# A change to a kernel

A Trainium2 kernel in raw Bass. Each change is traced through the code before it is run; then its result is given, and at the end why.

## The inputs

From the reference program:

~~~python
kernel_name = 'mk_conv_preact_d2_conv_nhwc768_r4_5d087d'
~~~

The reference program's inputs, by name, type and shape:

~~~text
x: float32 [16, 32, 32, 192]
L0_conv_w_qkv: float32 [576, 192]
L0_conv_b_qkv: float32 [576]
L0_conv_w_proj: float32 [192, 192]
L0_conv_b_proj: float32 [192]
L0_conv_rel_pos_h: float32 [63, 16]
L0_conv_rel_pos_w: float32 [63, 16]
L1_conv_registers: float32 [16, 192]
L1_conv_qkv_w: float32 [576, 192]
L1_conv_qkv_b: float32 [576]
L1_conv_out_w: float32 [192, 192]
L1_conv_out_b: float32 [192]
~~~

## The kernel

This version passes the check below. Parts that the changes do not touch are left out, as marked.

~~~python
import concourse.bass as bass
from concourse import mybir
from contextlib import ExitStack
B, H, W, C = 16, 32, 32, 192
S = H * W
NH, D = 12, 16
G, GH = 3, 4
TT = S // 128
CH = C // 2
REG = 16
KW = S + 32
WIN = 7
EPS = 1e-5
BIG = 60000.0
ROWS_MAX = (96, 112)
ROWS = 113
GC = GH * D
CG = C // 32
RELS = 4
QD, VAR, SLOTS = S // 4, 4, 3
PHASES = (2 * G, G)
UNITS = (2 * G * TT, G * (TT + 1))
STEPS = (UNITS[0] * 2, G * (2 + TT * GH))
ITEMS = (GH * 4 * 2, GH * TT)
HALF_UNITS = (6, 9)
SCORES, JOBS = (4, 3), 3
JOB_BANKS = ((4, 5, 7), (3, 4, 5))
TAIL = 3
RING = 2
def is_image(image, n):
    return isinstance(image, int) and image == n
def start_row(q):
    return min(max(q - WIN // 2, 0), H - WIN)
def key_rows(qt):
    return start_row(4 * qt), start_row(4 * qt + 3) + WIN
def query_rows(kt):
    seen = [q for q in range(H) if start_row(q) <= 4 * kt + 3 and start_row(q) + WIN > 4 * kt]
    return seen[0], seen[-1] + 1
def max_jobs(layer, image, part):
    return [("max", layer, image, part, n) for n in range(ITEMS[layer] + 1)]
def rel_jobs(image, g):
    return [("rel", 0, image, g, n) for n in range(RELS)]
def stat_jobs(layer, image):
    return [("stat", layer, image, 0, n) for n in range(2)]
MOVES = ("fill", "ask")
def fill(image, phase):
    return "fill", 0, image, phase, 0
def ask(image, phase):
    return "ask", 0, image, phase, 0
def cost(job):
    return {"rel": 4, "stat": 1, "max": (7, 5)[job[1]]}[job[0]]
def evenly(jobs, first, end):
    total, at, placed = sum(cost(job) for job in jobs), 0, []
    for job in jobs:
        placed.append((first + at * (end - first) // total, job))
        at += cost(job)
    return placed
def plan(steps, placed):
    after, jobs = [[] for _ in range(steps)], []
    for place, job in sorted(placed, key=lambda p: p[0]):
        if job[0] in MOVES:
            after[place].append((0, job, None))
            continue
        before = jobs[len(jobs) - JOBS] if len(jobs) >= JOBS else None
        after[place].append((len(jobs), job, before))
        jobs.append(job)
    return after
def in_turn(*jobs):
    return plan(len(jobs), list(enumerate(jobs)))
def last_job(after):
    jobs = [job for entries in after for _, job, _ in entries if job[0] not in MOVES]
    return jobs[-1] if jobs else None
def plan_l0(image, i1, n0):
    half = ITEMS[0] // 2
    placed = evenly(max_jobs(0, image, 2)[half:], 0, 10)
    placed += evenly(max_jobs(0, image, 3), 23, 41) + evenly(max_jobs(0, image, 4), 41, 59)
    placed += evenly(max_jobs(0, image, 5), 59, 76)
    placed += [(12 + n, job) for n, job in enumerate(rel_jobs(image, 2))]
    placed += [(16 * p - 33, ask(image, p)) for p in (3, 4, 5)] + [(16 * p - 32, fill(image, p)) for p in (3, 4, 5)]
    if i1 is not None:
        placed += evenly(max_jobs(1, i1, 0), 10, 23) + evenly(max_jobs(1, i1, 1), 77, 94)
    if n0 is not None:
        placed += [(40 + 10 * n, job) for n, job in enumerate(stat_jobs(0, n0))]
    return plan(STEPS[0], placed)
def plan_l1(image, i0, n0):
    last = [(65 + 5 * n, job) for n, job in enumerate(stat_jobs(1, i0) if i0 is not None else [])]
    if n0 is None:
        return plan(STEPS[1], evenly(max_jobs(1, image, 2), 5, 60) + last)
    placed = evenly(max_jobs(1, image, 2), 0, 25)
    placed += [(8 + n, job) for n, job in enumerate(rel_jobs(n0, 0))]
    placed += [(17 + n, job) for n, job in enumerate(rel_jobs(n0, 1))]
    placed += [(4, ask(n0, 0)), (5, ask(n0, 1)), (14, ask(n0, 2))]
    placed += [(11, fill(n0, 0)), (11, fill(n0, 1)), (20, fill(n0, 2))]
    placed += evenly(early_maxes(n0), 25, STEPS[1] - TAIL)
    return plan(STEPS[1], placed + last)
def early_maxes(image):
    return max_jobs(0, image, 0) + max_jobs(0, image, 1) + max_jobs(0, image, 2)[:ITEMS[0] // 2]
def first_phases(image, *more):
    return in_turn(*[ask(image, p) for p in range(SLOTS)], *rel_jobs(image, 0), fill(image, 0), fill(image, 1),
                   *rel_jobs(image, 1), fill(image, 2), *early_maxes(image), *more)
def block_stages(i0, i1, n0):
    if i1 is not None:
        yield "prep", 1, i1, []
    if i0 is not None:
        if n0 is not None:
            yield "stats", 0, n0, []
        yield "main", 0, i0, plan_l0(i0, i1, n0)
        yield "out", 0, i0, []
    else:
        yield "jobs", 1, i1, in_turn(*max_jobs(1, i1, 0), *max_jobs(1, i1, 1))
    if n0 is not None:
        yield "prep", 0, n0, []
    if i0 is not None:
        yield "stats", 1, i0, []
    if i1 is not None:
        yield "main", 1, i1, plan_l1(i1, i0, n0)
        yield "out", 1, i1, []
    else:
        yield "jobs", 0, n0, first_phases(n0, *stat_jobs(1, i0))
def before_loop():
    yield "stats", 0, 0, []
    yield "jobs", 0, 0, in_turn(*stat_jobs(0, 0))
    yield "prep", 0, 0, []
    yield "jobs", 0, 0, first_phases(0)
    yield from block_stages(0, None, 1)
def after_loop():
    yield from block_stages(B - 1, B - 2, None)
    yield from block_stages(None, B - 1, None)
def attention_kernel(nc, x, wqkv0, bqkv0, wo0, bo0, relh, relw, regs, wqkv1, bqkv1, wo1, bo1, out):
    F32, F16 = mybir.dt.float32, mybir.dt.float16
    ALU, ACT, AX = mybir.AluOpType, mybir.ActivationFunctionType, mybir.AxisListType
    WQKV, BQKV, WO, BO = (wqkv0, wqkv1), (bqkv0, bqkv1), (wo0, wo1), (bo0, bo1)
# ... lines 133 to 135 left out
    with ctx:
        def sb(name, shape, dt=F32):
            return ctx.enter_context(nc.sbuf_tensor(name, shape, dt))
        def sem(name):
            return ctx.enter_context(nc.semaphore(name))
        def sems(name):
            return [sem(f"{name}_l0"), sem(f"{name}_l1")]
        AR = sb("AR", [128, SLOTS, VAR, 2, GH, QD], F16)
        K0 = sb("K0", [128, NH, S], F16)
        A1, K1 = sb("A1", [128, NH, S], F16), sb("K1", [128, NH, KW], F16)
        queries = nc.dram_tensor("queries", (G, 2, D, 4, GH, QD), F16).ap()
        biases = nc.dram_tensor("biases", (G, 2, 32, 2, 4, GH, QD), F16).ap()
        mid = nc.dram_tensor("mid", (B, 128, TT, C), F32).ap()
        V = [sb(f"V{n}", [128, TT, NH, D + 1]) for n in range(2)]
# ... lines 150 to 152 left out
        xin = sb("xin", [128, TT, C])
        xres = sb("xres", [128, TT, C])
        xn = sb("xn", [128, 2, S])
        oraw = sb("oraw", [128, G, S])
        flat = oraw[:].rearrange("p g n -> p (g n)")
        HI = flat[:, 0:G * S // 2].bitcast(F16).rearrange("p (g n) -> p g n", g=G)
        LO = flat[:, G * S // 2:G * S].bitcast(F16).rearrange("p (g n) -> p g n", g=G)
        WT = [sb(f"WT{n}", [CH + 1, 2, 3 * C]) for n in range(2)]
        WOT = [sb(f"WOT{n}", [CH + 1, 2, C]) for n in range(2)]
        ident = sb("ident", [128, 128])
        gmat = sb("gmat", [CH, CH])
        Z = sb("Z", [128, 2, 2, 48, 4], F16)
        QA = sb("QA", [128, 2, GH, QD], F16)
# ... lines 166 to 175 left out
        negone = sb("negone", [CH, 2])
        mx = sb("mx", [128, ITEMS[0] // 2, 2])
        mxc = [sb("mxc0", [128, ITEMS[0] // 2]), sb("mxc1", [128, ITEMS[1]])]
        mrow = [sb("mrow0", [ITEMS[0] // 2, SLOTS, 128], F16), sb("mrow1", [ITEMS[1], G, 128], F16)]
        rcp = sb("rcp", [128, 2, 4, NH])
        wnat = flat[0:GC, 0:9 * C].rearrange("p (m c) -> p m c", m=9)
# ... lines 182 to 192 left out
        P = ctx.enter_context(nc.psum_tensor("P", [128, 8, 512], F32))
        def banks(a, n, rows=128):
            return P[0:rows, a:a + n, :].rearrange("p b n -> p (b n)")
# ... lines 196 to 198 left out
        stat_used = sems("stat_used")
        nb_done = sems("nb_done")
        xT_done = sems("xT_done")
        xn_act, xn_dve = sems("xn_act"), sems("xn_dve")
        qk_done = sems("qk_done")
        hi_done, lo_done = sems("hi_done"), sems("lo_done")
        v_done = sems("v_done")
        vc_done = sems("vc_done")
        q_in = [sem(f"q_in_set{k}") for k in range(2)]
        k_in = [[sem(f"k_in_l{m}_set{k}") for k in range(2)] for m in range(2)]
        rel_done, relhi_done, rello_done = sem("rel_done"), sem("relhi_done"), sem("rello_done")
        queries_out = [sem(f"queries_out_set{k}") for k in range(2)]
        biases_out = [sem(f"biases_out{g}") for g in range(G)]
        qa_in = [sem(f"qa_in{g}") for g in range(G)]
        ar_in = [sem(f"ar_in{p}") for p in range(PHASES[0])]
        ones_done, ones_again = sems("ones_done"), sem("ones_again")
        mid_out, mid_in = sem("mid_out"), sem("mid_in")
        smax_done = sems("smax_done")
        smax_used = sems("smax_used")
        comb_done = sem("comb_done")
        mrow_in = [[sem(f"mrow_in{p}_l{n}") for p in range(PHASES[n])] for n in range(2)]
# ... lines 220 to 224 left out
        rcp_done = sems("rcp_done")
        on_done = sems("on_done")
        ob_done = sems("ob_done")
        obc_done = sems("obc_done")
        y_done = sems("y_done")
        res_done = sems("res_done")
        out_in = sem("out_in")
        PER_ITEMS = [PHASES[n] * (ITEMS[n] + 1) for n in range(2)]
        PER_Q, PER_K, PER_QA, PER_AR = 12 * 16, 12 * 16, 4 * 16, 6 * 16
        PER_QUERIES, PER_BIASES = (8 * 16, 16 * 16), 4 * 16
        PER_MROW = (VAR * 16, 16)
        SUM_STEPS, POOL_STEPS = 3 * TT - 2, 3 * TT - 2 + 5
        ROWS_IN = (8 + NH - 1 + 12) * 16
        w_in = sems("w_in")
        tab_in = sem("tab_in")
        scratch_zero = sem("scratch_zero")
        consts_done = sem("consts_done")
        rows_done = sem("rows_done")
        rows_in = sem("rows_in")
# ... lines 244 to 255 left out
        def qk_cols(t, k):
            return t[:, 0:2 * C].rearrange("p (g k c) -> p g k c", g=G, k=2)[:, :, k, :]
        def run_stages(eng, stage):
            for s in before_loop():
                stage(*s)
            with eng.Fori(1, B - 1) as i:
                for s in block_stages(i, i - 1, i + 1):
                    stage(*s)
            for s in after_loop():
                stage(*s)
        def consumed(job):
            kind, layer, image, part, n = job
            if kind == "rel":
                return rello_done, (image * G + part) * RELS + n + 1
            if kind == "stat":
                return stat_used[layer], image * 2 + n + 1
            return smax_used[layer], image * PER_ITEMS[layer] + part * (ITEMS[layer] + 1) + n + 1
        def rel_view(bank, n, operand):
            table, part = n // 2, 8 * (n % 2)
            t = operand[:, table, :, :].rearrange("p h (l w) -> p h l w", w=16)
            if table == 0:
                return bank.rearrange("p (l h w) -> p h l w", l=8, h=GH), t[:, :, part:part + 8, :]
            return bank.rearrange("p (w h l) -> p h l w", w=8, h=GH), t[:, :, :, part:part + 8]
        def rows_to_operands(queue, L, im, part, copies, done, take_wait=None):
            def wait(ready, groups):
                queue.wait_ge(ready[L], im * G + groups)
                if take_wait:
                    take_wait((hi_done, lo_done).index(ready) + (0 if groups == 1 else 2))
            for k, (lo, hi) in enumerate(((0, 1), (1, G))):
                for n, (dst, r, src) in enumerate(copies):
                    if n == 0:
                        wait(hi_done, hi)
                    elif src is LO and copies[n - 1][2] is HI:
                        wait(lo_done, hi)
                    for j in range(GH):
                        row = part * GC + D * j
                        queue.dma_start(dst[r:r + D, GH * lo + j:GH * hi:GH, 0:S],
                                        src[row:row + D, lo:hi, :]).then_inc(done[k], 16)
        def blocked(t):
            return t.rearrange("p (v l w) -> p l v w", v=2, w=16)
        def as_image(t):
            return t.rearrange("p (l v w) -> p l v w", v=2, w=16)
        @block.sync
        def _(sp):
            sp.dma_start(xin[:], x_t[0]).then_inc(xin_in, 16)
            for n in range(2):
                if n:
# ... lines 303 to 311 left out
                if n == 0:
                    for k, t in enumerate((relh, relw)):
                        for copy in range(8):
                            sp.dma_start(rtab[:, k, copy * D:(copy + 1) * D], t).then_inc(tab_in, 16)
# ... lines 316 to 318 left out
            def static_rows():
# ... lines 320 to 326 left out
                    sp.dma_start(A1[r:r + 32, :, :],
                                 mask[:, n:n + 1, :].broadcast_to((32, NH, S))).then_inc(rows_in, 16)
                for h in range(NH):
                    sp.dma_start(K1[112:113, h, :], ones).then_inc(rows_in if h < NH - 1 else out_in, 16)
                sp.wait_ge(regkv_done, 1)
                for r, src in ((0, rhi), (16, rlo), (32, rhi)):
                    for j in range(GH):
                        sp.dma_start(K1[r:r + D, j:NH:GH, S:KW], src[D * j:D * j + D, :, :]).then_inc(rows_in, 16)
            def query_blocks(im, g):
                sp.wait_ge(queries_out[min(g, 1)], (im + 1) * PER_QUERIES[min(g, 1)])
                for a in range(4):
                    sp.dma_start(QA[32 * a:32 * a + 32, g % 2, :, :],
                                 queries[g, :, :, a, :, :].rearrange("s d h n -> (s d) h n")).then_inc(qa_in[g], 16)
            def biases_away(im, g):
                for s, (t, ready) in enumerate(((relhi, relhi_done), (rello, rello_done))):
                    sp.wait_ge(ready, (im * G + g + 1) * RELS)
                    for table in range(2):
                        sp.dma_start(biases[g, table, :, s].rearrange("k a h n -> k a (h n)"),
                                     t[:, table, :, :]).then_inc(biases_out[g], 16)
            def fill_slot(im, p):
                g, half = p // 2, p % 2
                if p >= SLOTS:
                    sp.wait_ge(st_done[0], im * STEPS[0] + (p - SLOTS + 1) * STEPS[0] // PHASES[0])
                else:
                    sp.wait_ge(biases_out[g], (im + 1) * PER_BIASES)
                for table in range(2):
                    for b in range(2):
                        rows_ = biases[g, table, D * b:D * b + D, :, 2 * half:2 * half + 2, :, :]
                        rows_ = rows_.rearrange("k s a h n -> (k s) (a h n)")
                        same = slice(2 * b, 2 * b + 2) if table == 0 else slice(b, VAR, 2)
                        sp.dma_start(AR[32 * table:32 * table + 32, p % SLOTS, same, :, :, :],
                                     rows_.unsqueeze(1).broadcast_to((32, 2, 2 * GH * QD))).then_inc(ar_in[p], 16)
            def operands_out(im):
                for k, (lo, hi) in enumerate(((0, 1), (1, G))):
                    if k:
                        query_blocks(im, 0)
                    for s, (t, ready) in enumerate(((HI, hi_done), (LO, lo_done))):
                        sp.wait_ge(ready[0], im * G + hi)
                        for g in range(lo, hi):
                            for j in range(GH):
                                sp.dma_start(queries[g, s, :, :, j, :],
                                             t[D * j:D * j + D, g, :].rearrange("d (a n) -> d a n", a=4)
                                             ).then_inc(queries_out[k], 16)
            def moves(job):
                what, layer, image, part, n = job
                if what == "fill":
                    fill_slot(image, part)
                    if part == 2:
                        query_blocks(image, 2)
                if what == "rel" and n == RELS - 1:
                    biases_away(image, part)
                if what == "max" and n == ITEMS[layer]:
                    sp.wait_ge(*consumed(job))
                    if layer == 0:
                        for v in range(VAR):
                            sp.dma_start(AR[96:97, part % SLOTS, v, :, :, :],
                                         mrow[0][:, part % SLOTS, :]).then_inc(mrow_in[0][part], 16)
                    else:
                        sp.dma_start(A1[ROWS_MAX[1]:ROWS_MAX[1] + 1, GH * part:GH * part + GH, :],
                                     mrow[1][:, part, :]).then_inc(mrow_in[1][part], 16)
            def stage(kind, L, im, after):
                if kind == "prep":
                    if L == 0:
                        filled = im * PER_AR
                        for p in range(0 if is_image(im, 0) else PHASES[0]):
                            sp.wait_ge(ar_in[p], filled)
                        operands_out(im)
                        query_blocks(im, 1)
                    else:
                        rows_to_operands(sp, L, im, 0, ((A1, 0, HI), (A1, 16, HI), (A1, 32, LO)), q_in)
                    if L == 0 and is_image(im, 0):
                        static_rows()
                if kind == "main" and L == 0 and not is_image(im, B - 1):
                    if not is_image(im, 0):
                        sp.wait_ge(out_in, im * 16)
                    sp.dma_start(xin[:], x_t[im + 1]).then_inc(xin_in, 16)
                if kind == "main" and L == 1:
                    seen = min(im + 3, B) if isinstance(im, int) else im + 3
                    moved, stored = seen * 4, im * 16 + 16
                    sp.wait_ge(xT_done[0], moved)
                    sp.wait_ge(nb_done[0], seen)
                    sp.wait_ge(out_in, stored)
                    sp.wait_ge(mid_out, stored)
                    sp.dma_start(xin[:], mid[im]).then_inc(mid_in, 16)
                for step, entries in enumerate(after):
                    if kind == "main" and L == 0 and step == STEPS[0] // G:
                        if is_image(im, 0):
                            sp.wait_ge(rows_in, ROWS_IN)
                            sp.wait_ge(out_in, 16)
                        else:
                            moved, stored = im * 4, im * 16
                            sp.wait_ge(xT_done[1], moved)
                            sp.wait_ge(nb_done[1], im)
                            sp.wait_ge(mid_out, stored)
                        sp.dma_start(xres[:], x_t[im]).then_inc(xres_in, 16)
                    for _, job, _ in entries:
                        moves(job)
                if kind == "out" and L == 0:
                    sp.wait_ge(res_done[0], im * 4 + 4)
                    sp.dma_start(mid[im], xres[:]).then_inc(mid_out, 16)
                if kind == "out" and L == 1:
                    sp.wait_ge(res_done[1], im * 4 + 4)
                    sp.dma_start(out_t[im], xin[:]).then_inc(out_in, 16)
            run_stages(sp, stage)
            sp.wait_ge(out_in, 16 * B + 16)
        @block.gpsimd
        def _(pool):
            step = [0]
            def chained(ins):
                step[0] += 1
                ins.then_inc(pool_chain, 1)
                pool.wait_ge(pool_chain, step[0])
# ... lines 439 to 441 left out
            chained(nc.gpsimd.memset(ident[:], 0.0))
            chained(nc.gpsimd.affine_select(out=ident[:], in_=ident[:], compare_op=ALU.not_equal, fill=1.0,
                                            base=0, pattern=[[-1, 128]], channel_multiplier=1))
            chained(nc.gpsimd.memset(flip, 0.0))
            chained(nc.gpsimd.affine_select(out=flip, in_=flip, compare_op=ALU.not_equal, fill=1.0,
                                            base=-62, pattern=[[1, 63]], channel_multiplier=1))
            chained(nc.gpsimd.memset(gmat[:], 1.0 / (CG * S)))
            gv = gmat[:].rearrange("p (a b) -> p a b", b=CG)
            chained(nc.gpsimd.affine_select(out=gv, in_=gv, compare_op=ALU.is_ge, fill=0.0, base=0,
                                            pattern=[[-CG, CH // CG], [0, CG]], channel_multiplier=1))
            chained(nc.gpsimd.affine_select(out=gv, in_=gv, compare_op=ALU.is_ge, fill=0.0, base=CG - 1,
                                            pattern=[[CG, CH // CG], [0, CG]], channel_multiplier=-1))
            nc.gpsimd.memset(onecol[:], 1.0)
# ... lines 455 to 459 left out
            def static_rows():
# ... lines 461 to 468 left out
                R = WIN // 2
                for n in range(2):
                    chained(nc.gpsimd.memset(mask[:, n, :], 0.0))
                    m = mask[:, n, :].rearrange("p (a b) -> p a b", b=W)
                    def select(lo, hi, base, step_q, cm):
                        sub = m[:, lo:hi, :] if n == 0 else m[:, :, lo:hi]
                        pat = [[step_q, hi - lo], [0, W]] if n == 0 else [[0, H], [step_q, hi - lo]]
                        chained(nc.gpsimd.affine_select(out=sub, in_=sub, compare_op=ALU.is_ge, fill=-BIG,
                                                        base=base, pattern=pat, channel_multiplier=cm))
# ... lines 478 to 483 left out
            def take_wait(n=4):
                nc.gpsimd.tensor_tensor(scratch[:, n:n + 1], negone[:, 0:1], negone[:, 1:2], ALU.mult)
            def statistics(L, im):
                tt, step = nc.gpsimd.tensor_tensor, [0]
                def counted(ins):
                    step[0] += 1
                    ins.then_inc(pool_steps[L], 1)
                def wait_steps():
                    pool.wait_ge(pool_steps[L], im * POOL_STEPS + step[0])
# ... lines 493 to 517 left out
                wait_steps()
                tt(nrm[:, 3, :], nrm[:, 3, :], negone[:], ALU.mult).then_inc(nb_done[L], 1)
                assert step[0] == POOL_STEPS
            def stage(kind, L, im, after):
                if kind == "stats":
                    statistics(L, im)
                    if L == 0 and is_image(im, 0):
                        static_rows()
                if kind == "prep":
                    copies = (((K0, 64, HI), (K0, 80, HI), (K0, 97, LO)), ((K1, 0, HI), (K1, 32, HI), (K1, 16, LO)))
                    rows_to_operands(pool, L, im, 1, copies[L], k_in[L], take_wait)
                again = kind == "jobs" and any(job[0] == "rel" for e in after for _, job, _ in e)
                if again or kind == "out" and (L == 0 or not (isinstance(im, int) and im + 2 >= B)):
                    g, image = (1, im) if again else (2, im) if L == 0 else (1, im + 2)
                    pool.wait_ge(biases_out[g], (image + 1) * PER_BIASES)
                    take_wait()
                    done, count = (ones_again, im + 1) if again else (ones_done[L], im + 1)
                    nc.gpsimd.memset(xn[CH:CH + 1, 1, :], 1.0).then_inc(done, 1)
                    pool.wait_ge(done, count)
            run_stages(pool, stage)
        @block.scalar
        def _(act):
            def copy(out_, in_, scale=1.0):
                return nc.scalar.activation(out_, in_, ACT.Copy, scale=scale)
            for n in range(2):
                act.wait_ge(w_in[n], 16 * 6)
                kb = qk_cols(WT[n][CH:CH + 1, 1, :], 1)
                copy(kb, kb, D ** -0.5).then_inc(kb_done, 1)
                for t in range(24):
                    m, c = t // 2, t % 2
                    act.wait_ge(tr_done, 24 * n + t + 1)
                    if m < 6:
                        dst = qk_cols(WT[n][0:CH, c, :], m // G)[:, m % G, :]
                    elif m < 9:
                        dst = WT[n][0:CH, c, m * GC:(m + 1) * GC]
                    else:
                        dst = WOT[n][0:CH, c, (m - 9) * GC:(m - 8) * GC]
                    copy(dst, P[0:CH, t % 4, 0:GC], D ** -0.5 if m // G == 1 else 1.0).then_inc(wt_done, 1)
            prepared = []
            def rows_moved():
                while prepared:
                    pl, pi = prepared.pop()
                    for k in range(2):
                        if pl == 0:
                            act.wait_ge(queries_out[k], (pi + 1) * PER_QUERIES[k])
                        else:
                            act.wait_ge(q_in[k], (pi + 1) * PER_Q)
                        act.wait_ge(k_in[pl][k], (pi + 1) * PER_K)
            def stage(kind, L, im, after):
                if kind == "prep":
                    act.wait_ge(nb_done[L], im + 1)
                    for half in range(2):
                        act.wait_ge(xT_done[L], im * 4 + 2 * half + 1)
                        dst, src = xn[0:CH, 0, 512 * half:512 * half + 512], P[0:CH, half, :]
                        if L == 0:
                            dst, src = blocked(dst), as_image(src)
                        nc.scalar.activation(dst, src, ACT.Identity, bias=nrm[:, 3, 0:1],
                                             scale=nrm[:, 2, 0:1]).then_inc(xn_act[L], 1)
                    for m, b in enumerate((6, 4, 0)):
                        act.wait_ge(qk_done[L], im * G + m + 1)
                        copy(HI[:, m, :], banks(b, 2)).then_inc(hi_done[L], 1)
                    for n, b in enumerate((2, 3, 6, 7)):
                        act.wait_ge(v_done[L], im * 4 + n + 1)
                        copy(V[L][:, 2 * n:2 * n + 2, :, 0:D],
                             P[:, b, 0:2 * C].rearrange("p (t h d) -> p t h d", t=2, h=NH)).then_inc(vc_done[L], 1)
                    prepared.append((L, im))
                if kind == "jobs":
                    for entries in after:
                        high_parts(entries, L)
                    rows_moved()
                if kind == "main" and L == 0:
                    for step in range(STEPS[0]):
                        u, j = step // 2, 2 * (step % 2)
                        if j == 0 and u >= RING:
                            act.wait_ge(pv_done[0], im * UNITS[0] + u - RING + 1)
                        act.wait_ge(st_done[0], im * STEPS[0] + step + 1)
                        b = 2 * (step % 2)
                        nc.scalar.activation(probs[:, u % RING, j:j + 2, :], P[:, b:b + 2, :],
                                             ACT.Exp).then_inc(p_done[0], 1)
                        high_parts(after[step], L)
                        if j and u and u % TT == 0:
                            phase_out(im, u // TT - 1)
                    phase_out(im, PHASES[0] - 1)
                if kind == "main" and L == 1:
                    step = 0
                    for g in range(G):
                        for u in range(TT + 1):
                            full = g * (TT + 1) + u
                            if full >= RING:
                                act.wait_ge(pv_done[1], im * UNITS[1] + full - RING + 1)
                            for j in range(GH if u else 2):
                                act.wait_ge(st_done[1], im * STEPS[1] + step + 1)
                                n = W * (query_rows(u - 1)[1] - query_rows(u - 1)[0]) if u else 512
                                nc.scalar.activation(probs[:, full % RING, j, 0:n], P[:, step % SCORES[1], 0:n],
                                                     ACT.Exp).then_inc(p_done[1], 1)
                                high_parts(after[step], L)
                                step += 1
                            if u == HALF_UNITS[0] + 1:
                                local_out(im, g, 0)
                            if u == 0 and g:
                                local_out(im, g - 1, 1)
                    local_out(im, G - 1, 1)
                if kind == "out":
                    for half in range(2):
                        act.wait_ge(ob_done[L], im * 2 + half + 1)
                        copy(xn[0:CH, :, half * 512:(half + 1) * 512],
                             P[0:CH, 2 * half:2 * half + 2, :]).then_inc(obc_done[L], 1)
            def high_parts(entries, L):
                for at, job, _ in entries:
                    if job[0] == "ask":
                        ask_queries(job[2], job[3])
                    if job[0] == "rel":
                        act.wait_ge(rel_done, consumed(job)[1])
                        src, dst = rel_view(P[:, JOB_BANKS[L][at % JOBS], :], job[4], relhi)
                        copy(dst, src).then_inc(relhi_done, 1)
            def ask_queries(im, p):
                g, half = p // 2, p % 2
                act.wait_ge(queries_out[min(g, 1)], (im + 1) * PER_QUERIES[min(g, 1)])
                src = queries[g, :, :, 2 * half:2 * half + 2, :, :].rearrange("s d a h n -> (s d) (a h n)")
                for r, rows_ in ((64, 2 * D), (97, D)):
                    act.dma_start(AR[r:r + rows_, p % SLOTS, :, :, :, :],
                                  src[0:rows_, :].unsqueeze(1).broadcast_to((rows_, VAR, 2 * GH * QD))
                                  ).then_inc(ar_in[p], 16)
            def phase_out(im, p):
                half = p % 2
                rows_moved()
                act.wait_ge(pv_done[0], im * UNITS[0] + TT * (p + 1))
                copy(as_image(oraw[:, p // 2, half * 512:(half + 1) * 512]),
                     blocked(P[:, 6, :])).then_inc(o_done[0], 1)
            def local_out(im, g, half):
                rows_moved()
                act.wait_ge(pv_done[1], im * UNITS[1] + g * (TT + 1) + HALF_UNITS[half])
                copy(oraw[:, g, half * 512:(half + 1) * 512], P[:, 6 + half, :]).then_inc(o_done[1], 1)
            run_stages(act, stage)
        @block.vector
        def _(dve):
            V_ = nc.vector
# ... lines 655 to 715 left out
            def stage(kind, L, im, after):
                if kind == "prep":
                    dve.wait_ge(nb_done[L], im + 1)
                    for half in range(2):
                        dve.wait_ge(xT_done[L], im * 4 + 2 * half + 2)
                        dst, src = xn[0:CH, 1, 512 * half:512 * half + 512], P[0:CH, 2 + half, :]
                        if L == 0:
                            dst, src = blocked(dst), as_image(src)
                        V_.tensor_scalar(dst, src, nrm[:, 2, 1:2], nrm[:, 3, 1:2],
                                         ALU.mult, ALU.add).then_inc(xn_dve[L], 1)
                    for m, b in enumerate((6, 4, 0)):
                        dve.wait_ge(hi_done[L], im * G + m + 1)
                        V_.tensor_tensor(LO[:, m, :], banks(b, 2), HI[:, m, :],
                                         ALU.subtract).then_inc(lo_done[L], 1)
                for entries in after:
                    low_parts(entries, L)
                if kind == "out":
                    dve.wait_ge(pv_done[L], im * UNITS[L] + UNITS[L])
                    for q in range(2):
                        dve.wait_ge(ot_done[L], im * TT + 4 * q + 4)
                        src = P[:, 4 * q:4 * q + 4, 0:NH * 32].rearrange("p t (h r) -> p t h r", r=32)
                        V_.reciprocal(rcp[:, q, :, :], src[:, :, :, D]).then_inc(rcp_done[L], 1)
                        dve.wait_ge(rcp_done[L], im * 2 + q + 1)
                        V_.tensor_tensor(onorm[:, 4 * q:4 * q + 4, :].rearrange("p t (h d) -> p t h d", h=NH),
                                         src[:, :, :, 0:D],
                                         rcp[:, q, :, :].unsqueeze(3).broadcast_to((128, 4, NH, D)),
                                         ALU.mult).then_inc(on_done[L], 1)
                    acc = xres if L == 0 else xin
                    if L == 0:
                        dve.wait_ge(xres_in, im * 16 + 16)
                    else:
                        dve.wait_ge(mid_in, im * 16 + 16)
                    for b in range(4):
                        dve.wait_ge(y_done[L], im * 4 + b + 1)
                        y = P[:, 4 + b, 0:2 * C].rearrange("p (t c) -> p t c", t=2)
                        V_.tensor_tensor(acc[:, 2 * b:2 * b + 2, :], y, acc[:, 2 * b:2 * b + 2, :],
                                         ALU.add).then_inc(res_done[L], 1)
            run_stages(dve, stage)
        @block.tensor
        def _(pe):
            mm = nc.tensor.matmul
            def chunks(out_, lhs, rhs):
                mm(out_, lhs(CH, 0), rhs(CH, 0), start=True, stop=False)
                return mm(out_, lhs(CH + 1, 1), rhs(CH + 1, 1), start=False, stop=True)
# ... lines 760 to 784 left out
            def project(L, im):
# ... lines 786 to 790 left out
                for half in range(2):
                    for c in range(2):
                        for t in range(4):
                            last = nc.tensor.transpose(P[0:CH, 2 * c + half, 128 * t:128 * t + 128],
                                                       src[:, 4 * half + t, c * CH:(c + 1) * CH], ident[:])
                        last.then_inc(xT_done[L], 1)
                y_read()
                if L == 1 and not is_image(im, 0):
# ... lines 799 to 817 left out
            def y_read():
                while unread_y:
                    yl, yi = unread_y.pop()
                    pe.wait_ge(res_done[yl], yi * 4 + 4)
            def banks_read(k):
                for ql, qi in unread_qkv:
                    if k == 0:
                        pe.wait_ge(lo_done[ql], qi * G + G)
                    else:
                        pe.wait_ge(vc_done[ql], qi * 4 + 2 * k)
                if k == 2:
                    unread_qkv.clear()
            def run_job(bank, job, before):
# ... lines 831 to 846 left out
                if what == "rel":
                    if n == 0:
                        pe.wait_ge(qa_in[part], (image + 1) * PER_QA)
                        if part:
                            pe.wait_ge(biases_out[part - 1], (image + 1) * PER_BIASES)
                    q = QA[:, part % 2, :, :].rearrange("p h (l w) -> p h l w", w=16)
                    table = n // 2
# ... lines 854 to 861 left out
                if n == 0 and layer == 0:
                    if part in (0, 2):
                        pe.wait_ge(k_in[0][part // 2], (image + 1) * PER_K)
                    if is_image(image, 0):
                        pe.wait_ge(rows_in, ROWS_IN)
                        pe.wait_ge(out_in, 16)
                    pe.wait_ge(ar_in[part], (image + 1) * PER_AR)
                if n == 0 and layer == 1 and part < 2:
# ... lines 870 to 893 left out
            def run_jobs(entries, L):
                for at, job, before in entries:
                    if job[0] not in MOVES:
                        banks_read(2)
                        run_job(P[:, JOB_BANKS[L][at % JOBS], :], job, before)
            def jobs_read(after):
                job = last_job(after)
                if job:
                    pe.wait_ge(*consumed(job))
            def attend_global(im, after):
                y_read()
                def use(u):
                    p, kt = u // TT, u % TT
                    pe.wait_ge(p_done[0], im * STEPS[0] + 2 * u + 2)
                    if u == 0:
                        banks_read(2)
                    elif kt == 0:
                        pe.wait_ge(o_done[0], im * PHASES[0] + p)
                    for j in range(GH):
                        last = mm(P[32 * j:32 * j + D + 1, 6, :], V[0][:, kt, GH * (p // 2) + j, :],
                                  probs[:, u % RING, j, :], start=(kt == 0), stop=(kt == TT - 1))
                    last.then_inc(pv_done[0], 1)
                for u in range(UNITS[0]):
# ... lines 917 to 919 left out
                    if u == 2 * TT - 1:
                        pe.wait_ge(biases_out[2], (im + 1) * PER_BIASES)
                    for k in range(2):
                        step = 2 * u + k
                        if step >= 2:
                            pe.wait_ge(p_done[0], im * STEPS[0] + step - 1)
                        if step < 2:
                            banks_read(step)
# ... lines 928 to 937 left out
            def attend_local(im, after):
                y_read()
                ends, step = [], 0
                def use(full):
                    g, u = full // (TT + 1), full % (TT + 1)
                    pe.wait_ge(p_done[1], im * STEPS[1] + ends[full])
                    slot = full % RING
                    if full == 0:
# ... lines 946 to 961 left out
                for full in range(UNITS[1]):
# ... lines 963 to 965 left out
                    for j in range(GH if u else 2):
                        if step >= SCORES[1]:
                            pe.wait_ge(p_done[1], im * STEPS[1] + step - SCORES[1] + 1)
                        if step < 2:
                            banks_read(step)
# ... lines 971 to 975 left out
                        else:
                            lo, hi = (W * r for r in query_rows(u - 1))
                            last = mm(bank[:, 0:hi - lo], K1[0:ROWS, h, 128 * (u - 1):128 * u],
                                      A1[0:ROWS, h, lo:hi], start=True, stop=True)
                        last.then_inc(st_done[1], 1)
                        run_jobs(after[step], 1)
# ... lines 982 to 986 left out
                jobs_read(after)
            def deliver(L, im):
                for t in range(TT):
                    if t % 4 == 0:
                        pe.wait_ge(o_done[L], im * 6 + 5 + t // 4)
                    for g in range(G):
                        last = nc.tensor.transpose(P[:, t, 128 * g:128 * g + 128],
                                                   oraw[:, g, 128 * t:128 * t + 128], ident[:])
                    last.then_inc(ot_done[L], 1)
                for q in range(2):
                    pe.wait_ge(on_done[L], im * 2 + q + 1)
                    for t in range(4 * q, 4 * q + 4):
                        for c in range(2):
                            last = nc.tensor.transpose(P[0:CH, 2 * q + c, 128 * (t % 4):128 * (t % 4) + 128],
                                                       onorm[:, t, c * CH:(c + 1) * CH], ident[:])
                    last.then_inc(ob_done[L], 1)
                if L == 0 or not (isinstance(im, int) and im + 2 >= B):
                    pe.wait_ge(ones_done[L], im + 1)
                for b in range(4):
                    pe.wait_ge(obc_done[L], im * 2 + b // 2 + 1)
                    for t in (2 * b, 2 * b + 1):
                        last = chunks(P[:, 4 + b, (t % 2) * C:(t % 2 + 1) * C],
                                      lambda k, s: xn[0:k, s, 128 * t:128 * t + 128],
                                      lambda k, s: WOT[L][0:k, s, :])
                    last.then_inc(y_done[L], 1)
                if L == 0:
                    unread_y.append((L, im))
            def stage(kind, L, im, after):
                if kind == "prep":
                    project(L, im)
                if kind == "jobs":
                    y_read()
                    for k in range(3 if unread_qkv else 0):
                        banks_read(k)
                    for entries in after:
                        run_jobs(entries, L)
                    jobs_read(after)
                    if any(job[0] == "rel" for entries in after for _, job, _ in entries):
                        again[0] += 1
                        pe.wait_ge(ones_again, again[0])
                if kind == "main" and L == 0:
                    attend_global(im, after)
                if kind == "main" and L == 1:
                    attend_local(im, after)
                if kind == "out":
                    deliver(L, im)
            run_stages(pe, stage)
_INS = ["x", "L0_conv_w_qkv", "L0_conv_b_qkv", "L0_conv_w_proj", "L0_conv_b_proj", "L0_conv_rel_pos_h",
        "L0_conv_rel_pos_w", "L1_conv_registers", "L1_conv_qkv_w", "L1_conv_qkv_b", "L1_conv_out_w",
        "L1_conv_out_b"]
def kernel(**inputs):
# ... lines 1038 to 1043 left out
    for name in _INS:
        a = _np.ascontiguousarray(inputs[name])
        arrays[f"in_{name}_dram"] = a
        args.append(nc.dram_tensor(f"in_{name}_dram", a.shape, _mybir.dt.from_np(a.dtype), kind="ExternalInput").ap())
    out = nc.dram_tensor("out_0_dram", (B, H, W, C), _mybir.dt.float32, kind="ExternalOutput").ap()
# ... lines 1049 to 1052 left out
~~~

## The check

Each version is built for the chip and then run in the instruction-level simulator with its race detector on. The run must end, and the outputs must be finite and agree with the reference within bounds. A version can fail by a data race, a semaphore race, a deadlock, NaN or inf, wrong values, a read of memory that it has not written, or a refusal by the build. The simulator fills memory that was never written with NaN and refuses most reads of bytes that still belong to an earlier tile.

## Change 1, to the kernel above

~~~diff
--- before.py
+++ after.py
@@ -27,6 +27,7 @@
 JOB_BANKS = ((4, 5, 7), (3, 4, 5))
 TAIL = 3
 RING = 2
+EARLY = 0
 def is_image(image, n):
     return isinstance(image, int) and image == n
 def start_row(q):
@@ -71,14 +72,13 @@
     jobs = [job for entries in after for _, job, _ in entries if job[0] not in MOVES]
     return jobs[-1] if jobs else None
 def plan_l0(image, i1, n0):
-    half = ITEMS[0] // 2
-    placed = evenly(max_jobs(0, image, 2)[half:], 0, 10)
-    placed += evenly(max_jobs(0, image, 3), 23, 41) + evenly(max_jobs(0, image, 4), 41, 59)
-    placed += evenly(max_jobs(0, image, 5), 59, 76)
-    placed += [(12 + n, job) for n, job in enumerate(rel_jobs(image, 2))]
+    placed = evenly(max_jobs(0, image, 2)[EARLY:], 0, 20)
+    placed += evenly(max_jobs(0, image, 3), 27, 45) + evenly(max_jobs(0, image, 4), 45, 61)
+    placed += evenly(max_jobs(0, image, 5), 61, 77)
+    placed += [(8 + n, job) for n, job in enumerate(rel_jobs(image, 2))]
     placed += [(16 * p - 33, ask(image, p)) for p in (3, 4, 5)] + [(16 * p - 32, fill(image, p)) for p in (3, 4, 5)]
     if i1 is not None:
-        placed += evenly(max_jobs(1, i1, 0), 10, 23) + evenly(max_jobs(1, i1, 1), 77, 94)
+        placed += evenly(max_jobs(1, i1, 0), 13, 32) + evenly(max_jobs(1, i1, 1), 77, 94)
     if n0 is not None:
         placed += [(40 + 10 * n, job) for n, job in enumerate(stat_jobs(0, n0))]
     return plan(STEPS[0], placed)
@@ -87,14 +87,14 @@
     if n0 is None:
         return plan(STEPS[1], evenly(max_jobs(1, image, 2), 5, 60) + last)
     placed = evenly(max_jobs(1, image, 2), 0, 25)
-    placed += [(8 + n, job) for n, job in enumerate(rel_jobs(n0, 0))]
-    placed += [(17 + n, job) for n, job in enumerate(rel_jobs(n0, 1))]
-    placed += [(4, ask(n0, 0)), (5, ask(n0, 1)), (14, ask(n0, 2))]
-    placed += [(11, fill(n0, 0)), (11, fill(n0, 1)), (20, fill(n0, 2))]
+    placed += [(2 + n, job) for n, job in enumerate(rel_jobs(n0, 0))]
+    placed += [(0, ask(n0, 0)), (5, fill(n0, 0)), (6, ask(n0, 1)), (6, fill(n0, 1))]
+    placed += [(24 + n, job) for n, job in enumerate(rel_jobs(n0, 1))]
+    placed += [(28, ask(n0, 2)), (28, fill(n0, 2))]
     placed += evenly(early_maxes(n0), 25, STEPS[1] - TAIL)
     return plan(STEPS[1], placed + last)
 def early_maxes(image):
-    return max_jobs(0, image, 0) + max_jobs(0, image, 1) + max_jobs(0, image, 2)[:ITEMS[0] // 2]
+    return max_jobs(0, image, 0) + max_jobs(0, image, 1) + max_jobs(0, image, 2)[:EARLY]
 def first_phases(image, *more):
     return in_turn(*[ask(image, p) for p in range(SLOTS)], *rel_jobs(image, 0), fill(image, 0), fill(image, 1),
                    *rel_jobs(image, 1), fill(image, 2), *early_maxes(image), *more)
@@ -207,7 +207,7 @@
         q_in = [sem(f"q_in_set{k}") for k in range(2)]
         k_in = [[sem(f"k_in_l{m}_set{k}") for k in range(2)] for m in range(2)]
         rel_done, relhi_done, rello_done = sem("rel_done"), sem("relhi_done"), sem("rello_done")
-        queries_out = [sem(f"queries_out_set{k}") for k in range(2)]
+        queries_out = [sem(f"queries_out{g}") for g in range(G)]
         biases_out = [sem(f"biases_out{g}") for g in range(G)]
         qa_in = [sem(f"qa_in{g}") for g in range(G)]
         ar_in = [sem(f"ar_in{p}") for p in range(PHASES[0])]
@@ -231,7 +231,7 @@
         out_in = sem("out_in")
         PER_ITEMS = [PHASES[n] * (ITEMS[n] + 1) for n in range(2)]
         PER_Q, PER_K, PER_QA, PER_AR = 12 * 16, 12 * 16, 4 * 16, 6 * 16
-        PER_QUERIES, PER_BIASES = (8 * 16, 16 * 16), 4 * 16
+        PER_QUERIES, PER_BIASES = 8 * 16, 4 * 16
         PER_MROW = (VAR * 16, 16)
         SUM_STEPS, POOL_STEPS = 3 * TT - 2, 3 * TT - 2 + 5
         ROWS_IN = (8 + NH - 1 + 12) * 16
@@ -333,7 +333,7 @@
                     for j in range(GH):
                         sp.dma_start(K1[r:r + D, j:NH:GH, S:KW], src[D * j:D * j + D, :, :]).then_inc(rows_in, 16)
             def query_blocks(im, g):
-                sp.wait_ge(queries_out[min(g, 1)], (im + 1) * PER_QUERIES[min(g, 1)])
+                sp.wait_ge(queries_out[g], (im + 1) * PER_QUERIES)
                 for a in range(4):
                     sp.dma_start(QA[32 * a:32 * a + 32, g % 2, :, :],
                                  queries[g, :, :, a, :, :].rearrange("s d h n -> (s d) h n")).then_inc(qa_in[g], 16)
@@ -357,22 +357,21 @@
                         sp.dma_start(AR[32 * table:32 * table + 32, p % SLOTS, same, :, :, :],
                                      rows_.unsqueeze(1).broadcast_to((32, 2, 2 * GH * QD))).then_inc(ar_in[p], 16)
             def operands_out(im):
-                for k, (lo, hi) in enumerate(((0, 1), (1, G))):
-                    if k:
+                for g in range(G):
+                    if g == 1:
                         query_blocks(im, 0)
                     for s, (t, ready) in enumerate(((HI, hi_done), (LO, lo_done))):
-                        sp.wait_ge(ready[0], im * G + hi)
-                        for g in range(lo, hi):
-                            for j in range(GH):
-                                sp.dma_start(queries[g, s, :, :, j, :],
-                                             t[D * j:D * j + D, g, :].rearrange("d (a n) -> d a n", a=4)
-                                             ).then_inc(queries_out[k], 16)
+                        sp.wait_ge(ready[0], im * G + g + 1)
+                        for j in range(GH):
+                            sp.dma_start(queries[g, s, :, :, j, :],
+                                         t[D * j:D * j + D, g, :].rearrange("d (a n) -> d a n", a=4)
+                                         ).then_inc(queries_out[g], 16)
             def moves(job):
                 what, layer, image, part, n = job
                 if what == "fill":
                     fill_slot(image, part)
-                    if part == 2:
-                        query_blocks(image, 2)
+                    if part in (0, 2):
+                        query_blocks(image, part // 2 + 1)
                 if what == "rel" and n == RELS - 1:
                     biases_away(image, part)
                 if what == "max" and n == ITEMS[layer]:
@@ -391,7 +390,6 @@
                         for p in range(0 if is_image(im, 0) else PHASES[0]):
                             sp.wait_ge(ar_in[p], filled)
                         operands_out(im)
-                        query_blocks(im, 1)
                     else:
                         rows_to_operands(sp, L, im, 0, ((A1, 0, HI), (A1, 16, HI), (A1, 32, LO)), q_in)
                     if L == 0 and is_image(im, 0):
@@ -400,14 +398,6 @@
                     if not is_image(im, 0):
                         sp.wait_ge(out_in, im * 16)
                     sp.dma_start(xin[:], x_t[im + 1]).then_inc(xin_in, 16)
-                if kind == "main" and L == 1:
-                    seen = min(im + 3, B) if isinstance(im, int) else im + 3
-                    moved, stored = seen * 4, im * 16 + 16
-                    sp.wait_ge(xT_done[0], moved)
-                    sp.wait_ge(nb_done[0], seen)
-                    sp.wait_ge(out_in, stored)
-                    sp.wait_ge(mid_out, stored)
-                    sp.dma_start(xin[:], mid[im]).then_inc(mid_in, 16)
                 for step, entries in enumerate(after):
                     if kind == "main" and L == 0 and step == STEPS[0] // G:
                         if is_image(im, 0):
@@ -421,6 +411,14 @@
                         sp.dma_start(xres[:], x_t[im]).then_inc(xres_in, 16)
                     for _, job, _ in entries:
                         moves(job)
+                    if kind == "main" and L == 1 and step == STEPS[1] // 2:
+                        seen = min(im + 3, B) if isinstance(im, int) else im + 3
+                        moved, stored = seen * 4, im * 16 + 16
+                        sp.wait_ge(xT_done[0], moved)
+                        sp.wait_ge(nb_done[0], seen)
+                        sp.wait_ge(out_in, stored)
+                        sp.wait_ge(mid_out, stored)
+                        sp.dma_start(xin[:], mid[im]).then_inc(mid_in, 16)
                 if kind == "out" and L == 0:
                     sp.wait_ge(res_done[0], im * 4 + 4)
                     sp.dma_start(mid[im], xres[:]).then_inc(mid_out, 16)
@@ -557,10 +555,10 @@
             def rows_moved():
                 while prepared:
                     pl, pi = prepared.pop()
+                    for g in range(G if pl == 0 else 0):
+                        act.wait_ge(queries_out[g], (pi + 1) * PER_QUERIES)
                     for k in range(2):
-                        if pl == 0:
-                            act.wait_ge(queries_out[k], (pi + 1) * PER_QUERIES[k])
-                        else:
+                        if pl == 1:
                             act.wait_ge(q_in[k], (pi + 1) * PER_Q)
                         act.wait_ge(k_in[pl][k], (pi + 1) * PER_K)
             def stage(kind, L, im, after):
@@ -632,7 +630,7 @@
                         copy(dst, src).then_inc(relhi_done, 1)
             def ask_queries(im, p):
                 g, half = p // 2, p % 2
-                act.wait_ge(queries_out[min(g, 1)], (im + 1) * PER_QUERIES[min(g, 1)])
+                act.wait_ge(queries_out[g], (im + 1) * PER_QUERIES)
                 src = queries[g, :, :, 2 * half:2 * half + 2, :, :].rearrange("s d a h n -> (s d) (a h n)")
                 for r, rows_ in ((64, 2 * D), (97, D)):
                     act.dma_start(AR[r:r + rows_, p % SLOTS, :, :, :, :],
@@ -993,6 +991,8 @@
                         last = nc.tensor.transpose(P[:, t, 128 * g:128 * g + 128],
                                                    oraw[:, g, 128 * t:128 * t + 128], ident[:])
                     last.then_inc(ot_done[L], 1)
+                if L == 0 or not (isinstance(im, int) and im + 2 >= B):
+                    pe.wait_ge(ones_done[L], im + 1)
                 for q in range(2):
                     pe.wait_ge(on_done[L], im * 2 + q + 1)
                     for t in range(4 * q, 4 * q + 4):
@@ -1000,8 +1000,6 @@
                             last = nc.tensor.transpose(P[0:CH, 2 * q + c, 128 * (t % 4):128 * (t % 4) + 128],
                                                        onorm[:, t, c * CH:(c + 1) * CH], ident[:])
                     last.then_inc(ob_done[L], 1)
-                if L == 0 or not (isinstance(im, int) and im + 2 >= B):
-                    pe.wait_ge(ones_done[L], im + 1)
                 for b in range(4):
                     pe.wait_ge(obc_done[L], im * 2 + b // 2 + 1)
                     for t in (2 * b, 2 * b + 1):
~~~

### Trace

1. The diff in order.
 - `EARLY = 0` is added.
 - `plan_l0` gets all 33 jobs of phase 2 at 0..20, layer-1 part 0 at 13..32 and `rel(image, 2)` at 8..11; phases 3, 4, 5 are re-spaced.
 - `plan_l1` moves `rel(n0, 0)` to 2..5, `rel(n0, 1)` to 24..27, and the asks and fills.
 - `early_maxes` drops phase 2.
 - `queries_out` becomes one semaphore per group, with `PER_QUERIES = 128`.
 - `operands_out` goes group by group.
 - `query_blocks(1)` moves from prep to `fill(0)`.
 - The `mid` load into `xin` moves to step 51.
 - `rows_moved` and `ask_queries` use the new semaphores.
 - In `deliver`, the `ones_done` wait moves above the `onorm` transposes.

2. Constants. TT=8, STEPS=(96,102), ITEMS=(32,32), PER_ITEMS=[198,99]. `max_jobs(0, image, 2)[0:]` has 33 jobs, and the `[:0]` counterpart is empty. Each job still appears once and parts stay in order, so `smax_used[0]` for phase 2 ends at image*198+99, as `consumed` computes.

3. Deadlines in main L0. Phase 2 begins at step 32, and its last max job is at 19. Phase 3 begins at 48 (last job by 44), phase 4 at 64 (by 60), phase 5 at 80 (by 76). Fills 3, 4, 5 are at 16, 32, 48, and asks are one step earlier, before the max jobs at 27, 45, 61. No phase needs a row whose jobs are issued later.

4. Does SP block on its own later work? In `plan_l1` at step 5, both `rel` n=3 and `fill(0)` are placed. The sort is stable and the rel list is added first, so `biases_away(0)` precedes the wait on `biases_out[0]`. `rel(1)` ends at 27 and `fill(2)` is at 28. `query_blocks(1)` is issued at step 5, before PE asks for `qa_in[1]` at 24. In `first_phases` the order rel0, fill0, fill1, rel1, fill2 also works. No cycle.

5. Queries count. Each group gets s=2 times GH=4, so 8 DMAs and 128 per image; image 0 waits for 128 and image 14 for 1920. The waits ask for all increments so far, matching the full-count rule of the Trainium skill's DMA page. Can the next image's increments fill a wait early? They follow `hi_done[0]` from ScalarE, which comes after `rows_moved` has waited on all three groups. SP also waits for all `ar_in[p]` before `operands_out`, covering the ask reads of DRAM. `biases_away` follows `rello_done`, hence the QA reads and the `qa_in` waits. Reuse of `queries` is ordered.

6. QA slots. Group 1 uses slot 1, last read by `rel(.,1)` of the previous image; SP waited for its `rello_done`. Group 2 overwrites slot 0 after `fill_slot(2)` waits on `biases_out[1]`, which follows rel 1 and so rel 0. Group 0 overwrites slot 0 in `operands_out`, after SP's wait for rel 2 of the previous image. All close.

7. HI/LO share `oraw`. The first `phase_out` or `local_out` calls `rows_moved`, which waits on `queries_out[0..2]` and both `k_in` (or `q_in` and `k_in`). The loop `range(G if pl == 0 else 0)` covers layer 0 and `if pl == 1` covers layer 1. Every DMA reader is waited for.

8. AR slots. `ask(n0, 0)` now runs at step 0 of main L1 and writes slot 0, last read by phase 3 of layer 0. ScalarE had already waited for every `st_done[0]` of that main stage. `ask(1)` and `ask(2)` are later still. In main L0, `ask(3)` follows the wait for `st_done` 16, the end of phase 0. `fill(4)` does not wait on `biases_out[2]` itself, but it waits for 32 scores, and PE waits for `biases_out[2]` at u=15 (step 30). The rel jobs at 8..11 precede that.

9. Relhi/rello. Their definitions are left out, but the ones row of `xn` is rewritten after bias moves, which suggests sharing with `xn`. Formerly PE met `ar_in[2]` in main L1 through the early phase-2 jobs, ordering the bias reads before ScalarE's `copy(xn[0:CH...])`. With EARLY=0 that wait disappears. Does anything order `biases_out[1]` before that copy? Pool waits for `biases_out[1] >= (im+3)*64`, memsets and raises `ones_done[1]`. PE now waits for `ones_done` before any `ob_done`, and ScalarE copies only after `ob_done`. The moved wait replaces the lost edge. The exception im+2>=B has no rel jobs. At L0 the same order holds through `biases_out[2]`. For `first_phases`, `ones_again` covers it. PE's wait cannot hang, since Pool needs no `ob_done`.

10. Earlier rel jobs. `rel(n0, 0)` at step 2 may overwrite `xn` early. `rel_done` comes from PE after the projection's matmuls, and the Trainium skill's TensorE page says matmuls complete in program order. `run_jobs` calls `banks_read(2)` first, so banks 3, 4, 5 have been read. Part 0's reuse of relhi follows PE's `biases_out[2]` wait; parts 1 and 2 wait on `biases_out[part - 1]`.

11. Interleaving. Layer-0 phase 2 (0..19) now mixes with rel and layer-1 part 0 (13..31), which mixes with phase 3 from 27. Banks rotate by `at % 3`, and PE receives `before`, the job three back, whose `consumed` is counted per kind and layer. A mixed order gives correct counts. `mxc`, `mrow` and `smax_used` are split by layer. Could shared `mx` or single `comb_done` be hit by layer 1? `mx` holds 16x2 values, the layer-0 pairs reduced into `mxc0` of 16, while `mxc1` holds 32 directly; this fits layer-0-only use. The body of `low_parts` and part of `run_job` are left out, so this is not fully proved. The printed lines show no conflict.

12. The `mid` load. Step 51 exists in all L1 plans (length 102). Its four waits moved with it. `xin` is next used by VectorE in `out`, after `mid_in`. PE and ScalarE need nothing from it in main. SP's waits before step 51 are on jobs placed at or before it. `mid_out` is ordered by the `stored` wait at step 32 of main L0 before the next store. No hazard.

13. K0 and row waits. Phase 2's n=0 job waits for `k_in[0][1]` and `ar_in[2]`, now in main L0, before phase 2 reads those groups. `mrow_in` for phase 2 targets AR row 96 slot 2, last read by phase 5 of the previous image, finished before the phase-2 jobs.

14. Weighing. No printed line gives a certain fault. The riskiest new access is ScalarE's write into `xn` in `out` of layer 1 beside the bias DMA's reads; it is closed by `pe.wait_ge(ones_done[L], im + 1)` above the transposes. The remaining risk is interleaving in hidden `low_parts`. The forecast is a pass.

Verdict before the run: it passes the check (chance of passing: 82 in 100).

### Result

The version passed the check. It also gave the right result on a Trainium2 chip.

## Why change 1 passed

A near version failed with a data race:

~~~text
RaceCondition: Single-core race (core 0)
WRITE(xn) without proper synchronization with prior op READ(xn) that updates biases_out1 to 144, but this WRITE only waited on biases_out1 >= 128. The prior op is SDMA packets on HWDGE queue of SP (qSPDynamicHW) engines 0,1,2,3,4,5,6,7,8,9,10,11,12,13,14,15 (#334 on engine 0).
Prior Instruction I-565 :  SP DMACopy wait:S[relhi_done]>=R[SP_tmp_562] out=[dt.float16@biases_set+524288:[[8192, 32], [1024, 4], [1, 1024]]] in=[dt.float16@xn_set:[[4096, 128], [1, 1], [1, 1024]]] queue=qSPDynamicHW mode=Copy oob_is_err=True cce_op=AluOpType.bypass single_packet=False ant_dge_precooked=False  update:S[biases_out1]+=16
[cut]
~~~

From that version to this one:

~~~diff
--- before.py
+++ after.py
@@ -992,4 +992,6 @@
                                                    oraw[:, g, 128 * t:128 * t + 128], ident[:])
                     last.then_inc(ot_done[L], 1)
+                if L == 0 or not (isinstance(im, int) and im + 2 >= B):
+                    pe.wait_ge(ones_done[L], im + 1)
                 for q in range(2):
                     pe.wait_ge(on_done[L], im * 2 + q + 1)
@@ -999,6 +1001,4 @@
                                                        onorm[:, t, c * CH:(c + 1) * CH], ident[:])
                     last.then_inc(ob_done[L], 1)
-                if L == 0 or not (isinstance(im, int) and im + 2 >= B):
-                    pe.wait_ge(ones_done[L], im + 1)
                 for b in range(4):
                     pe.wait_ge(obc_done[L], im * 2 + b // 2 + 1)
~~~

With `EARLY = 0`, main of layer 1 loses PE's `ar_in[2]` wait. That wait had carried `biases_out[1]`, because `fill_slot` of phase 2 waits on it. Group 1's bias DMAs read `xn`, and the message shows `in=[dt.float16@xn_set...`. In stage "out", ScalarE then writes `xn` with `copy(xn[0:CH, :, ...])`.

The edge that remains is `pe.wait_ge(ones_done[L], im + 1)`. Pool raises `ones_done` only after `pool.wait_ge(biases_out[g], (image + 1) * PER_BIASES)`. Here PE meets it before the transposes that raise `ob_done`, and the copy waits on `ob_done`.

In the near version the wait stood after that loop, so it guarded only PE's projection matmuls. `ob_done` could then rise without it. The message fits: 128 is two images of 4*16, and 144 is the first of image 2's four DMAs. The first layer-1 out stage (im 0) should have 192. The writer is not named; likely it is ScalarE's copy. At layer 0, `pe.wait_ge(biases_out[2], ...)` at `u == 2 * TT - 1` already gives the order.

The rule comes from the message (a write to `xn` must have waited for the reading DMA's increments) and from the Trainium skill's DMA page, where only the full count shows completion. The edge itself comes from the code.

The trace in hindsight. The forecast was right. Step 9 decided it: it found the lost `ar_in[2]` edge and the moved wait that replaces it.

Step 10 is false in "`run_jobs` calls `banks_read(2)` first, so banks 3, 4, 5 have been read": that call waits only on `vc_done` (ScalarE, V banks). VectorE's `LO` read of banks 4 and 5 is covered by `lo_done` in `banks_read(0)`, which `attend_local` meets at step 0.

Step 9's sharing of relhi/rello with `xn` was a guess from the ones row. The near version's message confirms it for the group 1 read it prints. Step 11 rested on the left-out `low_parts` and `run_job`; the pass settles its doubt for the simulated run.

To carry over. When early jobs are moved out of a stage, list the semaphores their waits carried indirectly (here `ar_in[2]` for `biases_out[1]`), and check that a remaining wait stands before the increment that releases the writer of the shared buffer, not merely before a later matmul.
